# A change to a kernel

A Trainium2 kernel in raw Bass. Each change is traced through the code before it is run; then its result is given, and at the end why.

## The inputs

From the reference program:

~~~python
kernel_name = 'mk_dlrm_tower_d1_rec_r8_f79c23'
~~~

The reference program's inputs, by name, type and shape:

~~~text
r_dense_features: float32 [2048, 128]
ids: int32 [2048, 26]
tbl_0: float32 [1000, 128]
tbl_1: float32 [12500, 128]
tbl_2: float32 [1000, 128]
tbl_3: float32 [125000, 128]
tbl_4: float32 [1250, 128]
tbl_5: float32 [1000, 128]
tbl_6: float32 [12500, 128]
tbl_7: float32 [12500, 128]
tbl_8: float32 [1000, 128]
tbl_9: float32 [1250, 128]
tbl_10: float32 [1250, 128]
tbl_11: float32 [1000, 128]
tbl_12: float32 [1000, 128]
tbl_13: float32 [1250, 128]
tbl_14: float32 [12500, 128]
tbl_15: float32 [1000, 128]
tbl_16: float32 [12500, 128]
tbl_17: float32 [1000, 128]
tbl_18: float32 [12500, 128]
tbl_19: float32 [12500, 128]
tbl_20: float32 [1000, 128]
tbl_21: float32 [1000, 128]
tbl_22: float32 [1250, 128]
tbl_23: float32 [1000, 128]
tbl_24: float32 [1250, 128]
tbl_25: float32 [1000, 128]
W_top1: float32 [607, 512]
b_top1: float32 [512]
W_top2: float32 [512, 256]
b_top2: float32 [256]
W_top3: float32 [256, 1]
~~~

## The kernel

This version passes the check below.

~~~python
import numpy as np
import concourse.bass as bass
from concourse import mybir
from contextlib import ExitStack
BATCH, DIM, TABLES = 2048, 128, 26
VOCAB = [1000, 12500, 1000, 125000, 1250, 1000, 12500, 12500, 1000, 1250, 1250, 1000, 1000, 1250,
         12500, 1000, 12500, 1000, 12500, 12500, 1000, 1000, 1250, 1000, 1250, 1000]
FEATURES = TABLES + 1
PAIRS = FEATURES * (FEATURES - 1) // 2
HIDDEN1, HIDDEN2 = 512, 256
LOOKUPS = 11
LOOKED_UP = [t for t in range(TABLES) if VOCAB[t] == 1000][:LOOKUPS]
GATHERED = [t for t in range(TABLES) if t not in LOOKED_UP]
ORDER = [t + 1 for t in LOOKED_UP] + [t + 1 for t in GATHERED] + [0]
SIDE = FEATURES - 1
BAND = 5
BLOCK, SEGMENTS, SEGMENT, GAP = 256, 3, 86, 2
def pair_list():
    pairs = []
    for r0 in range(0, SIDE - 1, BAND):
        pairs += [(r, s) for r in range(r0, r0 + BAND) for s in range(r0 + BAND - 1, SIDE)]
    pairs.append((SIDE - 1, SIDE - 1))
    for i in range(BAND - 1):
        pairs += [(r0 + i, s) for r0 in range(0, SIDE - 1, BAND) for s in range(r0 + i, r0 + BAND - 1)]
    return pairs
def pair_rows():
    rows = []
    for r, s in pair_list():
        a, b = sorted((ORDER[r], ORDER[s + 1]))
        rows.append(DIM + a * FEATURES - a * (a + 1) // 2 + (b - a - 1))
    assert len(set(rows)) == PAIRS
    return rows
def dlrm_tower(nc, dense, ids_gathered, ids_looked_up, tables, w1_dense, w1_pairs, b1, w2, b2, w3, out):
    fp32, fp32r = mybir.dt.float32, mybir.dt.float32r
    i32, i16, u32 = mybir.dt.int32, mybir.dt.int16, mybir.dt.uint32
    ALU, ACT = mybir.AluOpType, mybir.ActivationFunctionType
    TILE = 128
    TILES = BATCH // TILE
    BLOCKS = BATCH // BLOCK
    BY_ROWS = list(range(LOOKUPS, FEATURES))
    GROUPS = -(-len(BY_ROWS) // 4)
    GROUP = [BY_ROWS[len(BY_ROWS) * e // GROUPS:len(BY_ROWS) * (e + 1) // GROUPS] for e in range(GROUPS)]
    ROW_SLOTS = 2 * GROUPS - 1
    CHUNKS = 8
    HALF = 16
    KCH = [128, 128, PAIRS - 256, DIM]
    N1, N2 = HIDDEN1 // 128, HIDDEN2 // 128
    HOTS, HOT_PITCH = 8, SEGMENTS * SEGMENT + 2
    RAW, LIDS = 6, 4
    LOOKS = BLOCKS * LOOKUPS
    timed = []
    def at(time, *step):
        timed.append((time, len(timed), step))
    def look_time(k, h):
        b, i = divmod(k, LOOKUPS)
        return b - 1 + (i + h / 2 + (0.2 if b > 0 else 0.0)) / LOOKUPS
    for i in range(LOOKUPS):
        at(look_time(i - RAW, 0) - 0.002 if i >= RAW else -2.0 + i / 100, "load", i)
        at(look_time(i - 1, 0) - 0.001 if i >= 1 else -1.5, "split", i)
    for k in range(LOOKS):
        at(look_time(k - LIDS, 1) + 0.002 if k >= LIDS else -1.995 + k / 100, "lids", k)
        for h in range(2):
            at(look_time(k - 1, h) + 0.001 if k >= 1 else -1.4 + h / 10, "hots", k, h)
            at(look_time(k, h), "look", k, h)
    def embed_time(t, e):
        return (t / 2 - 0.7 if t >= 2 else (-0.3, 0.02)[t]) + 0.06 * e
    for t in range(TILES):
        for e in range(GROUPS):
            at(embed_time(t, e), "embed", t, e)
        before = (t + 1) * GROUPS - 1 - ROW_SLOTS
        at(embed_time(*divmod(before, GROUPS)) + 0.001 if before >= 0 else -1.9, "drow", t)
        for n in (2 * t, 2 * t + 1):
            for h in range(2):
                at(t / 2 + 0.10 + 0.2 * (n % 2) + 0.1 * h, "gram", n, h)
        at(t / 2 + 0.5, "pairs", t)
    for j in range(6):
        at(0.05 + 0.13 * j, "weights", j)
    for u in range(BLOCKS):
        late = u == BLOCKS - 1
        for c in range(2):
            at(u + 1.06 + 0.02 * c, "z", u, c)
        for n in range(N1):
            at(u + 1.13 + 0.09 * n, "l1", u, n)
        for n in range(N2):
            at(u + 1.54 + 0.09 * n, "l2", u, n)
        at(u + 1.74, "l3", u)
    STEPS = [step for _, _, step in sorted(timed)]
    def pair_of_looks(k):
        first = k - k % LOOKUPS % 2
        return first, first + 1 if first % LOOKUPS < LOOKUPS - 1 else first
    emb_bank_of, emb_before = {}, {}
    last_step = [None] * 3
    through = [-3, -2, -1]
    for now, s in enumerate(STEPS):
        if s[0] == "embed" or (s[0] == "look" and s[2] == 0 and pair_of_looks(s[1])[0] == s[1]):
            i = through.index(min(through))
            assert through[i] < now
            emb_bank_of[s], emb_before[s] = i, last_step[i]
            last_step[i] = s if s[0] == "embed" else ("look", pair_of_looks(s[1])[1], 1)
            through[i] = STEPS.index(last_step[i])
    mlp_uses = [s for s in STEPS if s[0] in ("z", "l1", "l2", "l3")]
    mlp_use = {s: i for i, s in enumerate(mlp_uses)}
    placed = {s: i + 1 for i, s in enumerate(s for s in STEPS if s[0] == "embed" or (
        s[0] == "look" and s[2] == 1 and pair_of_looks(s[1])[1] == s[1]))}
    over_raw = [s for s in placed if s[1] >= (LOOKUPS if s[0] == "look" else 2)][0]
    ctx = ExitStack()
    with ctx:
        def sb(name, shape, dt=fp32):
            return ctx.enter_context(nc.sbuf_tensor(name, shape, dt))
        def sem(name):
            return ctx.enter_context(nc.semaphore(name))
        def banks(name, n):
            return [ctx.enter_context(nc.psum_tensor(f"{name}{i}", [128, 512], fp32)) for i in range(n)]
        ident = sb("ident", [128, 128])
        emb_at = nc.sbuf_base
        emb = sb("emb", [128, 2 * BLOCK, FEATURES])
        raw = nc.alloc_sbuf_tensor_at("raw", [128, RAW, CHUNKS * DIM], fp32, offset=emb_at + BLOCK * FEATURES * 4)
        room_at = nc.sbuf_base
        room = sb("room", [128, 2 * (N1 + 3) * BLOCK])
        h1h = nc.alloc_sbuf_tensor_at("h1h", [128, N1, BLOCK], fp32r, offset=room_at)
        h1l = nc.alloc_sbuf_tensor_at("h1l", [128, N1, BLOCK], fp32r, offset=room_at + N1 * BLOCK * 4)
        zh_at = room_at + 2 * N1 * BLOCK * 4
        zh = nc.alloc_sbuf_tensor_at("zh", [128, 3, BLOCK], fp32r, offset=zh_at)
        zl = nc.alloc_sbuf_tensor_at("zl", [128, 3, BLOCK], fp32r, offset=zh_at + 3 * BLOCK * 4)
        h2 = nc.alloc_sbuf_tensor_at("h2", [128, N2, BLOCK], fp32, offset=zh_at)
        w1_stage = nc.alloc_sbuf_tensor_at("w1_stage", [128, 5, HIDDEN1], fp32, offset=room_at)
        w2_stage = nc.alloc_sbuf_tensor_at("w2_stage", [128, N1, HIDDEN2], fp32, offset=room_at + 5 * HIDDEN1 * 4)
        rows = sb("rows", [128, ROW_SLOTS, 4, DIM])
        table_hl = sb("table_hl", [128, LOOKUPS, 2, CHUNKS * DIM], fp32r)
        hot = sb("hot", [128, HOTS, HOT_PITCH], fp32r)
        lids = sb("lids", [128, LIDS, SEGMENTS, SEGMENT + GAP], i16)
        dense_h = sb("dense_h", [128, 2, BLOCK], fp32r)
        dense_l = sb("dense_l", [128, 2, BLOCK], fp32r)
        w1h = sb("w1h", [128, 4, HIDDEN1], fp32r)
        w1l = sb("w1l", [128, 4, HIDDEN1], fp32r)
        w2h = sb("w2h", [128, N1, HIDDEN2], fp32r)
        w2l = sb("w2l", [128, N1, HIDDEN2], fp32r)
        pairs = sb("pairs", [128, 2, PAIRS])
        gram_sb = sb("gram_sb", [128, SIDE, 32])
        turned = sb("turned", [128, SIDE, 32])
        gather_ids = sb("gather_ids", [128, TILES, len(GATHERED)], i32)
        w3_sb = sb("w3_sb", [128, N2])
        b1_sb = sb("b1_sb", [128, N1])
        b2_sb = sb("b2_sb", [128, N2])
        row_number = sb("row_number", [128, CHUNKS])
        row_number_i = sb("row_number_i", [128, CHUNKS], i32)
        y_rows = sb("y_rows", [128, TILE])
        emb_ps = banks("emb_ps", 3)
        mix_ps = banks("mix_ps", 2)
        mlp_ps = banks("mlp_ps", 3)
        first_ids_in, ids_in = sem("first_ids_in"), sem("ids_in")
        rows_in = [sem(f"rows_in{s}") for s in range(ROW_SLOTS)]
        dense_in = [sem(f"dense_in{s}") for s in range(2)]
        raw_in = [sem(f"raw_in{s}") for s in range(RAW)]
        lids_in = [sem(f"lids_in{s}") for s in range(LIDS)]
        weights_in = sem("weights_in")
        y_out = sem("y_out")
        zeroed, const_ready = sem("zeroed"), sem("const_ready")
        hot_used = sem("hot_used")
        embeds_done = sem("embeds_done")
        grams_done = sem("grams_done")
        mlp_full = sem("mlp_full")
        table_high = sem("table_high")
        emb_placed = sem("emb_placed")
        gram_out = sem("gram_out")
        pairs_done = sem("pairs_done")
        z_high = sem("z_high")
        h1_high = sem("h1_high")
        h2_ready = sem("h2_ready")
        y_ready = sem("y_ready")
        w_high = sem("w_high")
        stage_zeroed, w1_sum = sem("stage_zeroed"), sem("w1_sum")
        mix_zeroed = sem("mix_zeroed")
        table_low = sem("table_low")
        hot_ready = sem("hot_ready")
        turn_done = sem("turn_done")
        dense_low = sem("dense_low")
        z_low = sem("z_low")
        h1_low = sem("h1_low")
        w_low = sem("w_low")
        block = ctx.enter_context(nc.Block())
        def wait(engine, semaphore, count):
            if count > 0:
                engine.wait_ge(semaphore, count)
        def run(parts):
            for what, *n in STEPS:
                if what in parts:
                    parts[what](*n)
        def emb_bank(use):
            return emb_ps[emb_bank_of[use]]
        def mlp_bank(use):
            return mlp_ps[mlp_use[use] % 3]
        def wait_emb_bank(engine, use):
            before = emb_before[use]
            if before is not None:
                what, n, e = before
                if what == "embed" and e == GROUPS - 1:
                    engine.wait_ge(dense_low, n + 1)
                else:
                    engine.wait_ge(emb_placed, placed[before])
        def wait_mlp_bank(engine, use):
            if mlp_use[use] >= 3:
                what, u, *n = mlp_uses[mlp_use[use] - 3]
                if what == "z":
                    engine.wait_ge(z_low, 2 * u + n[0] + 1)
                elif what == "l1":
                    engine.wait_ge(h1_low, N1 * u + n[0] + 1)
                elif what == "l2":
                    engine.wait_ge(h2_ready, N2 * u + n[0] + 1)
                else:
                    engine.wait_ge(y_ready, u + 1)
        def samples(t):
            return slice(t % 4 * TILE, t % 4 * TILE + TILE)
        def dense_part(dense_x, t):
            return dense_x[:, t // 2 % 2, t % 2 * TILE:t % 2 * TILE + TILE]
        def z_part(z_x, bank, c):
            if c == 0:
                return z_x[:, 0:2, :], bank[:, :].rearrange("p (c s) -> p c s", c=2)
            return z_x[0:KCH[2], 2, :], bank[0:KCH[2], 0:BLOCK]
        @block.sync
        def _(sp):
            def load(i):
                wait(sp, table_low, i - RAW + 1)
                sp.dma_start(raw[:, i % RAW, :], tables[LOOKED_UP[i]].rearrange("(p c) d -> p (c d)", c=CHUNKS)) \
                    .then_inc(raw_in[i % RAW], 16)
                if i == 2:
                    sp.dma_start(gather_ids[:, 1:TILES, :], ids_gathered[:, 1:TILES, :]).then_inc(ids_in, 16)
            def load_lids(k):
                wait(sp, hot_ready, CHUNKS * (k - LIDS + 1))
                b, i = divmod(k, LOOKUPS)
                sp.dma_start(lids[:, k % LIDS, :, :].rearrange("p g s -> p (g s)"),
                             ids_looked_up[i, b:b + 1, :].to_broadcast([128, SEGMENTS * (SEGMENT + GAP)])) \
                    .then_inc(lids_in[k % LIDS], 16)
            def drow(t):
                use = t * GROUPS + GROUPS - 1
                wait(sp, embeds_done, use - ROW_SLOTS + 1)
                sp.dma_start(rows[:, use % ROW_SLOTS, len(GROUP[-1]) - 1, :], dense[t * TILE:(t + 1) * TILE, :]) \
                    .then_inc(dense_in[t % 2], 16)
            def weights(j):
                if j > 0:
                    return
                sp.dma_start(w1_stage[:, 0, :], w1_pairs[0:128, :]).then_inc(weights_in, 16)
                sp.dma_start(w1_stage[:, 1, :], w1_pairs[128:256, :]).then_inc(weights_in, 16)
                sp.wait_ge(stage_zeroed, 1)
                sp.dma_start(w1_stage[0:KCH[2], 2, :], w1_pairs[256:PAIRS, :]).then_inc(weights_in, 16)
                sp.dma_start(w1_stage[:, 3, :], w1_dense[0:DIM, :]).then_inc(weights_in, 16)
                sp.dma_start(w1_stage[:, 4, :], w1_dense[DIM:2 * DIM, :]).then_inc(weights_in, 16)
                sp.dma_start(w2_stage[:, :, :], w2.rearrange("(c p) n -> p c n", p=128)).then_inc(weights_in, 16)
                sp.dma_start(w3_sb[:, :], w3).then_inc(weights_in, 16)
                sp.dma_start(b1_sb[:, :], b1).then_inc(weights_in, 16)
                sp.dma_start(b2_sb[:, :], b2).then_inc(weights_in, 16)
            sp.dma_start(gather_ids[:, 0, :], ids_gathered[:, 0, :]).then_inc(first_ids_in, 16)
            run({"load": load, "lids": load_lids, "drow": drow, "weights": weights})
        @block.gpsimd
        def _(pool):
            pool.memset(ident[:, :], 0.0).then_inc(zeroed, 1)
            pool.iota(row_number_i[:, :], pattern=[[1, CHUNKS]], base=0, channel_multiplier=CHUNKS) \
                .then_inc(zeroed, 1)
            pool.wait_ge(zeroed, 2)
            pool.affine_select(out=ident[:, :], in_=ident[:, :], compare_op=ALU.not_equal, fill=1.0,
                               base=0, pattern=[[-1, 128]], channel_multiplier=1).then_inc(const_ready, 1)
            pool.tensor_copy(row_number[:, :], row_number_i[:, :]).then_inc(const_ready, 1)
            pool.wait_ge(first_ids_in, 16)
            for t in range(TILES):
                if t == 1:
                    pool.wait_ge(ids_in, 16)
                for e in range(GROUPS):
                    use = t * GROUPS + e
                    wait(pool, embeds_done, use - ROW_SLOTS + 1)
                    for q, f in enumerate(GROUP[e]):
                        g = f - LOOKUPS
                        if g < len(GATHERED):
                            pool.indirect_dma_start(
                                out=rows[:, use % ROW_SLOTS, q, :], out_offset=None, in_=tables[GATHERED[g]],
                                in_offset=bass.IndirectOffsetOnAxis(ap=gather_ids[:, t, g:g + 1], axis=0),
                            ).then_inc(rows_in[use % ROW_SLOTS], 16)
        def rows_landed(t, e):
            use = t * GROUPS + e
            return 16 * sum(len(GROUP[n % GROUPS]) - (n % GROUPS == GROUPS - 1)
                            for n in range(use % ROW_SLOTS, use + 1, ROW_SLOTS))
        @block.tensor
        def _(pe):
            def look(k, h):
                first, _ = pair_of_looks(k)
                use, i = ("look", first, 0), k % LOOKUPS
                bank = emb_bank(use)[:, BLOCK * (k - first):BLOCK * (k - first) + BLOCK]
                if h == 0:
                    if k == first:
                        wait_emb_bank(pe, use)
                    if k < LOOKUPS:
                        pe.wait_ge(table_low, k + 1)
                for c in range(h * CHUNKS // 2, (h + 1) * CHUNKS // 2):
                    n = k * CHUNKS + c
                    pe.wait_ge(hot_ready, n + 1)
                    cols = slice(DIM * c, DIM * c + DIM)
                    pe.matmul(bank, table_hl[:, i, 0, cols], hot[:, n % HOTS, 0:BLOCK], start=(c == 0), stop=False)
                    pe.matmul(bank, table_hl[:, i, 1, cols], hot[:, n % HOTS, 0:BLOCK],
                              start=False, stop=(c == CHUNKS - 1)).then_inc(hot_used, 1)
            def embed(t, e):
                use, n = ("embed", t, e), t * GROUPS + e
                pe.wait_ge(rows_in[n % ROW_SLOTS], rows_landed(t, e))
                if e == GROUPS - 1:
                    pe.wait_ge(dense_in[t % 2], 16 * (t // 2 + 1))
                wait_emb_bank(pe, use)
                for q in range(len(GROUP[e])):
                    last = pe.transpose(emb_bank(use)[:, 128 * q:128 * q + 128], rows[:, n % ROW_SLOTS, q, :], ident[:, :])
                last.then_inc(embeds_done, 1)
            def gram(n, h):
                t, side = n // 2, n % 2
                bank = mix_ps[n % 2]
                if h == 0:
                    if side == 0:
                        b = t // 2
                        pe.wait_ge(emb_placed, max(
                            [placed["look", pair_of_looks(k)[1], 1] for k in range(b * LOOKUPS, (b + 1) * LOOKUPS)] +
                            [placed["embed", t, e] for e in range(GROUPS)]))
                    wait(pe, gram_out, n - 1)
                for q in range(h * HALF // 2, (h + 1) * HALF // 2):
                    for j in range(4):
                        s = t % 4 * TILE + 32 * j + HALF * side + q
                        last = pe.matmul(bank[32 * j:32 * j + SIDE, SIDE * q:SIDE * q + SIDE],
                                         emb[:, s, 1:FEATURES], emb[:, s, 0:SIDE], start=True, stop=True)
                if h == 1:
                    last.then_inc(grams_done, 1)
            def z(u, c):
                use = ("z", u, c)
                if c == 0:
                    pe.wait_ge(pairs_done, 2 * u + 2)
                wait_mlp_bank(pe, use)
                for d in ((0, 1), (2,))[c]:
                    for t in range(2):
                        at_col = BLOCK * (d % 2) + TILE * t
                        last = pe.transpose(mlp_bank(use)[0:KCH[d], at_col:at_col + TILE],
                                            pairs[:, t, 128 * d:128 * d + KCH[d]], ident[:, :])
                last.then_inc(mlp_full, 1)
            def l1(u, n):
                use = ("l1", u, n)
                bank, cols = mlp_bank(use)[:, 0:BLOCK], slice(128 * n, 128 * n + 128)
                if u == 0 and n == 0:
                    pe.wait_ge(w_low, 6)
                wait_mlp_bank(pe, use)
                for c in (3, 0, 1, 2):
                    if c == 3:
                        high, low = dense_h[:, u % 2, :], dense_l[:, u % 2, :]
                        pe.wait_ge(dense_low, 2 * u + 2)
                    else:
                        high, low = zh[0:KCH[c], c, :], zl[0:KCH[c], c, :]
                        pe.wait_ge(z_low, 2 * u + c // 2 + 1)
                    k = KCH[c]
                    pe.matmul(bank, w1h[0:k, c, cols], high, start=(c == 3), stop=False)
                    pe.matmul(bank, w1l[0:k, c, cols], high, start=False, stop=False)
                    last = pe.matmul(bank, w1h[0:k, c, cols], low, start=False, stop=(c == 2))
                last.then_inc(mlp_full, 1)
            def l2(u, n):
                use = ("l2", u, n)
                bank, cols = mlp_bank(use)[:, 0:BLOCK], slice(128 * n, 128 * n + 128)
                wait_mlp_bank(pe, use)
                for c in range(N1):
                    pe.wait_ge(h1_low, N1 * u + c + 1)
                    pe.matmul(bank, w2h[:, c, cols], h1h[:, c, :], start=(c == 0), stop=False)
                    pe.matmul(bank, w2l[:, c, cols], h1h[:, c, :], start=False, stop=False)
                    last = pe.matmul(bank, w2h[:, c, cols], h1l[:, c, :], start=False, stop=(c == N1 - 1))
                last.then_inc(mlp_full, 1)
            def l3(u):
                use = ("l3", u)
                wait_mlp_bank(pe, use)
                pe.wait_ge(h2_ready, N2 * (u + 1))
                for c in range(N2):
                    for t in range(2):
                        last = pe.matmul(mlp_bank(use)[32 * t:32 * t + 1, 0:TILE], w3_sb[:, c:c + 1],
                                         h2[:, c, TILE * t:TILE * t + TILE], start=(c == 0), stop=(c == N2 - 1))
                last.then_inc(mlp_full, 1)
            pe.wait_ge(const_ready, 2)
            pe.wait_ge(mix_zeroed, 2)
            run({"look": look, "embed": embed, "gram": gram, "z": z, "l1": l1, "l2": l2, "l3": l3})
        @block.scalar
        def _(act):
            def split(i):
                act.wait_ge(raw_in[i % RAW], 16 * (i // RAW + 1))
                act.activation(table_hl[:, i, 0, :], raw[:, i % RAW, :], ACT.Copy).then_inc(table_high, 1)
            def place(step, to, bank):
                if step == over_raw:
                    act.wait_ge(table_low, LOOKUPS)
                act.activation(to, bank, ACT.Copy).then_inc(emb_placed, 1)
            def look(k, h):
                first, last = pair_of_looks(k)
                if h == 0 or k < last:
                    return
                n, i, half = last - first + 1, first % LOOKUPS, k // LOOKUPS % 2 * BLOCK
                act.wait_ge(hot_used, CHUNKS * (k + 1))
                place(("look", k, 1), emb[:, half:half + BLOCK, i:i + n],
                      emb_bank(("look", first, 0))[:, 0:BLOCK * n].rearrange("p (k s) -> p s k", k=n))
            def embed(t, e):
                use = ("embed", t, e)
                bank, n = emb_bank(use), len(GROUP[e])
                act.wait_ge(embeds_done, GROUPS * t + e + 1)
                if e == GROUPS - 1:
                    act.activation(dense_part(dense_h, t), bank[:, 128 * n - 128:128 * n], ACT.Copy)
                place(use, emb[:, samples(t), GROUP[e][0]:GROUP[e][0] + n],
                      bank[:, 0:128 * n].rearrange("p (k s) -> p s k", k=n))
            def gram(n, h):
                if h == 0:
                    return
                t, side = n // 2, n % 2
                act.wait_ge(grams_done, n + 1)
                if side == 0:
                    wait(act, turn_done, t)
                act.activation(gram_sb[:, :, HALF * side:HALF * side + HALF].rearrange("p r q -> p q r"),
                               mix_ps[n % 2][:, 0:SIDE * HALF].rearrange("p (q r) -> p q r", r=SIDE), ACT.Copy) \
                    .then_inc(gram_out, 1)
            def pair_copies(t):
                act.wait_ge(turn_done, t + 1)
                if t >= 2:
                    act.wait_ge(mlp_full, mlp_use["z", t // 2 - 1, 1] + 1)
                col = 0
                for r0 in range(0, SIDE - 1, BAND):
                    wide = SIDE - (r0 + BAND - 1)
                    act.activation(pairs[:, t % 2, col:col + BAND * wide].rearrange("p (r s) -> p r s", r=BAND),
                                   turned[:, r0:r0 + BAND, r0 + BAND - 1:SIDE], ACT.Copy)
                    col += BAND * wide
                act.activation(pairs[:, t % 2, col:col + 1], turned[:, SIDE - 1, SIDE - 1:SIDE], ACT.Copy)
                col += 1
                for i in range(BAND - 1):
                    wide = BAND - 1 - i
                    last = act.activation(
                        pairs[:, t % 2, col:col + BAND * wide].rearrange("p (k s) -> p k s", k=BAND),
                        bass.AP(turned, 33 * i, [[SIDE * 32, 128], [33 * BAND, BAND], [1, wide]]), ACT.Copy)
                    col += BAND * wide
                assert col == PAIRS
                last.then_inc(pairs_done, 1)
            def z(u, c):
                act.wait_ge(mlp_full, mlp_use["z", u, c] + 1)
                if u == 0 and c == 0:
                    act.wait_ge(w_low, 6)
                high, bank = z_part(zh, mlp_bank(("z", u, c)), c)
                act.activation(high, bank, ACT.Copy).then_inc(z_high, 1)
            def l1(u, n):
                bank = mlp_bank(("l1", u, n))[:, 0:BLOCK]
                act.wait_ge(mlp_full, mlp_use["l1", u, n] + 1)
                act.activation(h1h[:, n, :], bank, ACT.Relu, bias=b1_sb[:, n:n + 1])
                act.activation(bank, bank, ACT.Relu, bias=b1_sb[:, n:n + 1]).then_inc(h1_high, 1)
            def l2(u, n):
                use = ("l2", u, n)
                act.wait_ge(mlp_full, mlp_use[use] + 1)
                act.activation(h2[:, n, :], mlp_bank(use)[:, 0:BLOCK], ACT.Relu,
                               bias=b2_sb[:, n:n + 1]).then_inc(h2_ready, 1)
            def l3(u):
                use = ("l3", u)
                act.wait_ge(mlp_full, mlp_use[use] + 1)
                wait(act, y_out, 16 * u)
                act.activation(y_rows[:, :], mlp_bank(use)[:, 0:TILE], ACT.Copy).then_inc(y_ready, 1)
                act.wait_ge(y_ready, u + 1)
                act.dma_start(out[u * BLOCK:(u + 1) * BLOCK, :].rearrange("(t s) o -> t (s o)", t=2),
                              y_rows[0:64:32, :]).then_inc(y_out, 16)
            def weights(j):
                act.wait_ge(weights_in, 16 * 9)
                if j == 3:
                    act.wait_ge(w1_sum, 1)
                if j < 4:
                    act.activation(w1h[:, j, :], w1_stage[:, j, :], ACT.Copy).then_inc(w_high, 1)
                else:
                    half = slice(2 * (j - 4), 2 * (j - 4) + 2)
                    act.activation(w2h[:, half, :], w2_stage[:, half, :], ACT.Copy).then_inc(w_high, 1)
            run({"split": split, "look": look, "embed": embed, "gram": gram, "pairs": pair_copies, "z": z,
                 "l1": l1, "l2": l2, "l3": l3, "weights": weights})
            act.wait_ge(y_out, 16 * BLOCKS)
        @block.vector
        def _(dve):
            def split(i):
                dve.wait_ge(table_high, i + 1)
                dve.tensor_tensor(table_hl[:, i, 1, :], raw[:, i % RAW, :], table_hl[:, i, 0, :].bitcast(fp32),
                                  ALU.subtract).then_inc(table_low, 1)
            def hots(k, h):
                if h == 0:
                    dve.wait_ge(lids_in[k % LIDS], 16 * (k // LIDS + 1))
                for c in range(h * CHUNKS // 2, (h + 1) * CHUNKS // 2):
                    n = k * CHUNKS + c
                    wait(dve, hot_used, n - HOTS + 1)
                    dve.tensor_scalar(hot[:, n % HOTS, 0:SEGMENTS * SEGMENT], lids[:, k % LIDS, :, 0:SEGMENT],
                                      row_number[:, c:c + 1], None, ALU.is_equal).then_inc(hot_ready, 1)
            def embed(t, e):
                if e < GROUPS - 1:
                    return
                use, n = ("embed", t, e), len(GROUP[e])
                dve.wait_ge(emb_placed, placed[use])
                dve.tensor_tensor(dense_part(dense_l, t), emb_bank(use)[:, 128 * n - 128:128 * n],
                                  dense_part(dense_h, t).bitcast(fp32), ALU.subtract).then_inc(dense_low, 1)
            def gram(n, h):
                if h == 0 or n % 2 == 0:
                    return
                t = n // 2
                dve.wait_ge(gram_out, n + 1)
                wait(dve, pairs_done, t)
                dve.transpose(turned[:, :, :].bitcast(u32), gram_sb[:, :, :].bitcast(u32)).then_inc(turn_done, 1)
            def z(u, c):
                dve.wait_ge(z_high, 2 * u + c + 1)
                low, bank = z_part(zl, mlp_bank(("z", u, c)), c)
                dve.tensor_tensor(low, bank, z_part(zh, mlp_bank(("z", u, c)), c)[0].bitcast(fp32), ALU.subtract) \
                    .then_inc(z_low, 1)
            def l1(u, n):
                dve.wait_ge(h1_high, N1 * u + n + 1)
                dve.tensor_tensor(h1l[:, n, :], mlp_bank(("l1", u, n))[:, 0:BLOCK], h1h[:, n, :].bitcast(fp32),
                                  ALU.subtract).then_inc(h1_low, 1)
            def weights(j):
                if j == 0:
                    dve.wait_ge(weights_in, 16 * 9)
                    dve.tensor_tensor(w1_stage[:, 3, :], w1_stage[:, 3, :], w1_stage[:, 4, :], ALU.add) \
                        .then_inc(w1_sum, 1)
                dve.wait_ge(w_high, j + 1)
                if j < 4:
                    dve.tensor_tensor(w1l[:, j, :], w1_stage[:, j, :], w1h[:, j, :].bitcast(fp32), ALU.subtract) \
                        .then_inc(w_low, 1)
                else:
                    half = slice(2 * (j - 4), 2 * (j - 4) + 2)
                    dve.tensor_tensor(w2l[:, half, :], w2_stage[:, half, :], w2h[:, half, :].bitcast(fp32),
                                      ALU.subtract).then_inc(w_low, 1)
            dve.memset(w1_stage[:, 2, :], 0.0).then_inc(stage_zeroed, 1)
            for bank in mix_ps:
                dve.memset(bank[:, :], 0.0).then_inc(mix_zeroed, 1)
            dve.wait_ge(const_ready, 2)
            run({"split": split, "hots": hots, "embed": embed, "gram": gram, "z": z, "l1": l1, "weights": weights})
def kernel(**inputs):
    import concourse.bacc as bacc
    from concourse.bass_utils import run_bass_kernel_spmd
    ids = np.asarray(inputs["ids"])
    w1 = np.asarray(inputs["W_top1"])
    low_ids = np.ascontiguousarray(ids[:, LOOKED_UP].T).view(np.int16)[:, 0::2].reshape(LOOKUPS, -1, BLOCK)
    low_ids = np.pad(low_ids, ((0, 0), (0, 0), (0, SEGMENTS * SEGMENT - BLOCK)))
    low_ids = np.pad(low_ids.reshape(LOOKUPS, -1, SEGMENTS, SEGMENT), ((0, 0), (0, 0), (0, 0), (0, GAP)))
    arrays = {
        "dense": np.ascontiguousarray(inputs["r_dense_features"]),
        "ids_gathered": np.ascontiguousarray(ids[:, GATHERED].reshape(-1, 128, len(GATHERED)).transpose(1, 0, 2)),
        "ids_looked_up": np.ascontiguousarray(low_ids.reshape(LOOKUPS, -1, SEGMENTS * (SEGMENT + GAP))),
        "w1_dense": np.ascontiguousarray(np.concatenate([w1[:DIM], w1[DIM + PAIRS:]])),
        "w1_pairs": np.ascontiguousarray(w1[pair_rows()]),
        "b1": np.ascontiguousarray(np.asarray(inputs["b_top1"]).reshape(-1, 128).T),
        "w2": np.ascontiguousarray(inputs["W_top2"]),
        "b2": np.ascontiguousarray(np.asarray(inputs["b_top2"]).reshape(-1, 128).T),
        "w3": np.ascontiguousarray(np.asarray(inputs["W_top3"]).reshape(-1, 128).T),
    }
    for t in range(TABLES):
        table = np.asarray(inputs[f"tbl_{t}"])
        fill = 1024 - VOCAB[t] if t in LOOKED_UP else 0
        arrays[f"table{t}"] = np.ascontiguousarray(np.pad(table, ((0, fill), (0, 0))))
    nc = bacc.Bacc("TRN2", target_bir_lowering=False, num_devices=1, dynamic_dma_scratch_size=4096)
    ap = {name: nc.dram_tensor(name, a.shape, mybir.dt.from_np(a.dtype), kind="ExternalInput").ap()
          for name, a in arrays.items()}
    out = nc.dram_tensor("y", (BATCH, 1), mybir.dt.float32, kind="ExternalOutput").ap()
    dlrm_tower(nc, ap["dense"], ap["ids_gathered"], ap["ids_looked_up"],
               [ap[f"table{t}"] for t in range(TABLES)], ap["w1_dense"], ap["w1_pairs"],
               ap["b1"], ap["w2"], ap["b2"], ap["w3"], out)
    return run_bass_kernel_spmd(nc, [arrays], core_ids=[0]).results[0]["y"]
~~~

## The check

Each version is built for the chip and then run in the instruction-level simulator with its race detector on. The run must end, and the outputs must be finite and agree with the reference within bounds. A version can fail by a data race, a semaphore race, a deadlock, NaN or inf, wrong values, a read of memory that it has not written, or a refusal by the build. The simulator fills memory that was never written with NaN and refuses most reads of bytes that still belong to an earlier tile.

## Change 1, to the kernel above

~~~diff
--- before.py
+++ after.py
@@ -8,13 +8,13 @@
 FEATURES = TABLES + 1
 PAIRS = FEATURES * (FEATURES - 1) // 2
 HIDDEN1, HIDDEN2 = 512, 256
-LOOKUPS = 11
+FIRST_LOOKUPS, LOOKUPS = 6, 11
 LOOKED_UP = [t for t in range(TABLES) if VOCAB[t] == 1000][:LOOKUPS]
-GATHERED = [t for t in range(TABLES) if t not in LOOKED_UP]
-ORDER = [t + 1 for t in LOOKED_UP] + [t + 1 for t in GATHERED] + [0]
+ORDER = [t + 1 for t in LOOKED_UP] + [t + 1 for t in range(TABLES) if t not in LOOKED_UP] + [0]
+GATHERED = [f - 1 for f in ORDER[FIRST_LOOKUPS:-1]]
 SIDE = FEATURES - 1
 BAND = 5
-BLOCK, SEGMENTS, SEGMENT, GAP = 256, 3, 86, 2
+BLOCK = 256
 def pair_list():
     pairs = []
     for r0 in range(0, SIDE - 1, BAND):
@@ -37,42 +37,45 @@
     TILE = 128
     TILES = BATCH // TILE
     BLOCKS = BATCH // BLOCK
-    BY_ROWS = list(range(LOOKUPS, FEATURES))
-    GROUPS = -(-len(BY_ROWS) // 4)
-    GROUP = [BY_ROWS[len(BY_ROWS) * e // GROUPS:len(BY_ROWS) * (e + 1) // GROUPS] for e in range(GROUPS)]
-    ROW_SLOTS = 2 * GROUPS - 1
+    def grouped(features):
+        n = -(-len(features) // 4)
+        return [features[len(features) * e // n:len(features) * (e + 1) // n] for e in range(n)]
+    GROUP = [grouped(list(range(FIRST_LOOKUPS if t < BLOCK // TILE else LOOKUPS, FEATURES))) for t in range(TILES)]
+    GROUP_USES = [(t, e) for t in range(TILES) for e in range(len(GROUP[t]))]
+    GROUP_NO = {use: n for n, use in enumerate(GROUP_USES)}
+    ROW_SLOTS = 7
     CHUNKS = 8
-    HALF = 16
+    HALF, BURSTS = 16, 4
     KCH = [128, 128, PAIRS - 256, DIM]
     N1, N2 = HIDDEN1 // 128, HIDDEN2 // 128
-    HOTS, HOT_PITCH = 8, SEGMENTS * SEGMENT + 2
+    HOTS = 8
     RAW, LIDS = 6, 4
-    LOOKS = BLOCKS * LOOKUPS
+    LOOKS = [(b, i) for b in range(BLOCKS) for i in range(LOOKUPS if b else FIRST_LOOKUPS)]
     timed = []
     def at(time, *step):
         timed.append((time, len(timed), step))
     def look_time(k, h):
-        b, i = divmod(k, LOOKUPS)
-        return b - 1 + (i + h / 2 + (0.2 if b > 0 else 0.0)) / LOOKUPS
+        b, i = LOOKS[k]
+        return b - 1 + (i + h / 2) / (LOOKUPS if b else FIRST_LOOKUPS) + (0.02 if b else 0.0)
+    def embed_time(t, e):
+        return (t / 2 - 0.7 if t >= 2 else (-0.2, 0.3)[t]) + 0.06 * e * 4 / len(GROUP[t])
     for i in range(LOOKUPS):
-        at(look_time(i - RAW, 0) - 0.002 if i >= RAW else -2.0 + i / 100, "load", i)
-        at(look_time(i - 1, 0) - 0.001 if i >= 1 else -1.5, "split", i)
-    for k in range(LOOKS):
+        at(-1.6 + 0.1 * i if i >= RAW else -2.0 + i / 100, "load", i)
+        at((-1.5, -1.3)[i] if i < 2 else -1.1 + 0.1 * i, "split", i)
+    for k in range(len(LOOKS)):
         at(look_time(k - LIDS, 1) + 0.002 if k >= LIDS else -1.995 + k / 100, "lids", k)
         for h in range(2):
-            at(look_time(k - 1, h) + 0.001 if k >= 1 else -1.4 + h / 10, "hots", k, h)
+            at(look_time(k - 1, h) + 0.001 if k >= 1 else -1.4 + h / 50, "hots", k, h)
             at(look_time(k, h), "look", k, h)
-    def embed_time(t, e):
-        return (t / 2 - 0.7 if t >= 2 else (-0.3, 0.02)[t]) + 0.06 * e
     for t in range(TILES):
-        for e in range(GROUPS):
+        for e in range(len(GROUP[t])):
             at(embed_time(t, e), "embed", t, e)
-        before = (t + 1) * GROUPS - 1 - ROW_SLOTS
-        at(embed_time(*divmod(before, GROUPS)) + 0.001 if before >= 0 else -1.9, "drow", t)
+        before = GROUP_NO[t, len(GROUP[t]) - 1] - ROW_SLOTS
+        at(embed_time(*GROUP_USES[before]) + 0.001 if before >= 0 else -1.9, "drow", t)
         for n in (2 * t, 2 * t + 1):
-            for h in range(2):
-                at(t / 2 + 0.10 + 0.2 * (n % 2) + 0.1 * h, "gram", n, h)
-        at(t / 2 + 0.5, "pairs", t)
+            for h in range(BURSTS):
+                at(t / 2 + 0.05 + 0.24 * (n % 2) + 0.06 * h + (0.07 if t == 1 else 0.0), "gram", n, h)
+        at(t / 2 + 0.54, "pairs", t)
     for j in range(6):
         at(0.05 + 0.13 * j, "weights", j)
     for u in range(BLOCKS):
@@ -86,8 +89,8 @@
         at(u + 1.74, "l3", u)
     STEPS = [step for _, _, step in sorted(timed)]
     def pair_of_looks(k):
-        first = k - k % LOOKUPS % 2
-        return first, first + 1 if first % LOOKUPS < LOOKUPS - 1 else first
+        first = k - LOOKS[k][1] % 2
+        return first, min(first + 1, k - LOOKS[k][1] + len([1 for b, _ in LOOKS if b == LOOKS[k][0]]) - 1)
     emb_bank_of, emb_before = {}, {}
     last_step = [None] * 3
     through = [-3, -2, -1]
@@ -102,7 +105,7 @@
     mlp_use = {s: i for i, s in enumerate(mlp_uses)}
     placed = {s: i + 1 for i, s in enumerate(s for s in STEPS if s[0] == "embed" or (
         s[0] == "look" and s[2] == 1 and pair_of_looks(s[1])[1] == s[1]))}
-    over_raw = [s for s in placed if s[1] >= (LOOKUPS if s[0] == "look" else 2)][0]
+    over_raw = [s for s in placed if s[1] >= (FIRST_LOOKUPS if s[0] == "look" else 2)][0]
     ctx = ExitStack()
     with ctx:
         def sb(name, shape, dt=fp32):
@@ -127,8 +130,8 @@
         w2_stage = nc.alloc_sbuf_tensor_at("w2_stage", [128, N1, HIDDEN2], fp32, offset=room_at + 5 * HIDDEN1 * 4)
         rows = sb("rows", [128, ROW_SLOTS, 4, DIM])
         table_hl = sb("table_hl", [128, LOOKUPS, 2, CHUNKS * DIM], fp32r)
-        hot = sb("hot", [128, HOTS, HOT_PITCH], fp32r)
-        lids = sb("lids", [128, LIDS, SEGMENTS, SEGMENT + GAP], i16)
+        hot = sb("hot", [128, HOTS, BLOCK], fp32r)
+        lids = sb("lids", [128, LIDS, BLOCK], i16)
         dense_h = sb("dense_h", [128, 2, BLOCK], fp32r)
         dense_l = sb("dense_l", [128, 2, BLOCK], fp32r)
         w1h = sb("w1h", [128, 4, HIDDEN1], fp32r)
@@ -194,7 +197,7 @@
             before = emb_before[use]
             if before is not None:
                 what, n, e = before
-                if what == "embed" and e == GROUPS - 1:
+                if what == "embed" and e == len(GROUP[n]) - 1:
                     engine.wait_ge(dense_low, n + 1)
                 else:
                     engine.wait_ge(emb_placed, placed[before])
@@ -227,14 +230,14 @@
                     sp.dma_start(gather_ids[:, 1:TILES, :], ids_gathered[:, 1:TILES, :]).then_inc(ids_in, 16)
             def load_lids(k):
                 wait(sp, hot_ready, CHUNKS * (k - LIDS + 1))
-                b, i = divmod(k, LOOKUPS)
-                sp.dma_start(lids[:, k % LIDS, :, :].rearrange("p g s -> p (g s)"),
-                             ids_looked_up[i, b:b + 1, :].to_broadcast([128, SEGMENTS * (SEGMENT + GAP)])) \
+                b, i = LOOKS[k]
+                sp.dma_start(lids[:, k % LIDS, :],
+                             ids_looked_up[i:i + 1, b * BLOCK:(b + 1) * BLOCK].to_broadcast([128, BLOCK])) \
                     .then_inc(lids_in[k % LIDS], 16)
             def drow(t):
-                use = t * GROUPS + GROUPS - 1
+                use = GROUP_NO[t, len(GROUP[t]) - 1]
                 wait(sp, embeds_done, use - ROW_SLOTS + 1)
-                sp.dma_start(rows[:, use % ROW_SLOTS, len(GROUP[-1]) - 1, :], dense[t * TILE:(t + 1) * TILE, :]) \
+                sp.dma_start(rows[:, use % ROW_SLOTS, len(GROUP[t][-1]) - 1, :], dense[t * TILE:(t + 1) * TILE, :]) \
                     .then_inc(dense_in[t % 2], 16)
             def weights(j):
                 if j > 0:
@@ -264,45 +267,46 @@
             for t in range(TILES):
                 if t == 1:
                     pool.wait_ge(ids_in, 16)
-                for e in range(GROUPS):
-                    use = t * GROUPS + e
+                for e, group in enumerate(GROUP[t]):
+                    use = GROUP_NO[t, e]
                     wait(pool, embeds_done, use - ROW_SLOTS + 1)
-                    for q, f in enumerate(GROUP[e]):
-                        g = f - LOOKUPS
-                        if g < len(GATHERED):
+                    for q, f in enumerate(group):
+                        if f < FEATURES - 1:
+                            g = f - FIRST_LOOKUPS
                             pool.indirect_dma_start(
                                 out=rows[:, use % ROW_SLOTS, q, :], out_offset=None, in_=tables[GATHERED[g]],
                                 in_offset=bass.IndirectOffsetOnAxis(ap=gather_ids[:, t, g:g + 1], axis=0),
                             ).then_inc(rows_in[use % ROW_SLOTS], 16)
-        def rows_landed(t, e):
-            use = t * GROUPS + e
-            return 16 * sum(len(GROUP[n % GROUPS]) - (n % GROUPS == GROUPS - 1)
-                            for n in range(use % ROW_SLOTS, use + 1, ROW_SLOTS))
+        def rows_landed(use):
+            return 16 * sum(len([f for f in GROUP[t][e] if f < FEATURES - 1])
+                            for t, e in GROUP_USES[use % ROW_SLOTS:use + 1:ROW_SLOTS])
         @block.tensor
         def _(pe):
             def look(k, h):
                 first, _ = pair_of_looks(k)
-                use, i = ("look", first, 0), k % LOOKUPS
+                use, i = ("look", first, 0), LOOKS[k][1]
                 bank = emb_bank(use)[:, BLOCK * (k - first):BLOCK * (k - first) + BLOCK]
                 if h == 0:
                     if k == first:
                         wait_emb_bank(pe, use)
-                    if k < LOOKUPS:
+                    if k < FIRST_LOOKUPS:
                         pe.wait_ge(table_low, k + 1)
+                    elif k == FIRST_LOOKUPS:
+                        pe.wait_ge(table_low, LOOKUPS)
                 for c in range(h * CHUNKS // 2, (h + 1) * CHUNKS // 2):
                     n = k * CHUNKS + c
                     pe.wait_ge(hot_ready, n + 1)
                     cols = slice(DIM * c, DIM * c + DIM)
-                    pe.matmul(bank, table_hl[:, i, 0, cols], hot[:, n % HOTS, 0:BLOCK], start=(c == 0), stop=False)
-                    pe.matmul(bank, table_hl[:, i, 1, cols], hot[:, n % HOTS, 0:BLOCK],
+                    pe.matmul(bank, table_hl[:, i, 0, cols], hot[:, n % HOTS, :], start=(c == 0), stop=False)
+                    pe.matmul(bank, table_hl[:, i, 1, cols], hot[:, n % HOTS, :],
                               start=False, stop=(c == CHUNKS - 1)).then_inc(hot_used, 1)
             def embed(t, e):
-                use, n = ("embed", t, e), t * GROUPS + e
-                pe.wait_ge(rows_in[n % ROW_SLOTS], rows_landed(t, e))
-                if e == GROUPS - 1:
+                use, n = ("embed", t, e), GROUP_NO[t, e]
+                pe.wait_ge(rows_in[n % ROW_SLOTS], rows_landed(n))
+                if e == len(GROUP[t]) - 1:
                     pe.wait_ge(dense_in[t % 2], 16 * (t // 2 + 1))
                 wait_emb_bank(pe, use)
-                for q in range(len(GROUP[e])):
+                for q in range(len(GROUP[t][e])):
                     last = pe.transpose(emb_bank(use)[:, 128 * q:128 * q + 128], rows[:, n % ROW_SLOTS, q, :], ident[:, :])
                 last.then_inc(embeds_done, 1)
             def gram(n, h):
@@ -312,15 +316,15 @@
                     if side == 0:
                         b = t // 2
                         pe.wait_ge(emb_placed, max(
-                            [placed["look", pair_of_looks(k)[1], 1] for k in range(b * LOOKUPS, (b + 1) * LOOKUPS)] +
-                            [placed["embed", t, e] for e in range(GROUPS)]))
+                            [placed["look", pair_of_looks(k)[1], 1] for k in range(len(LOOKS)) if LOOKS[k][0] == b] +
+                            [placed["embed", t, e] for e in range(len(GROUP[t]))]))
                     wait(pe, gram_out, n - 1)
-                for q in range(h * HALF // 2, (h + 1) * HALF // 2):
+                for q in range(h * HALF // BURSTS, (h + 1) * HALF // BURSTS):
                     for j in range(4):
                         s = t % 4 * TILE + 32 * j + HALF * side + q
                         last = pe.matmul(bank[32 * j:32 * j + SIDE, SIDE * q:SIDE * q + SIDE],
                                          emb[:, s, 1:FEATURES], emb[:, s, 0:SIDE], start=True, stop=True)
-                if h == 1:
+                if h == BURSTS - 1:
                     last.then_inc(grams_done, 1)
             def z(u, c):
                 use = ("z", u, c)
@@ -386,20 +390,20 @@
                 first, last = pair_of_looks(k)
                 if h == 0 or k < last:
                     return
-                n, i, half = last - first + 1, first % LOOKUPS, k // LOOKUPS % 2 * BLOCK
+                n, i, half = last - first + 1, LOOKS[first][1], LOOKS[k][0] % 2 * BLOCK
                 act.wait_ge(hot_used, CHUNKS * (k + 1))
                 place(("look", k, 1), emb[:, half:half + BLOCK, i:i + n],
                       emb_bank(("look", first, 0))[:, 0:BLOCK * n].rearrange("p (k s) -> p s k", k=n))
             def embed(t, e):
                 use = ("embed", t, e)
-                bank, n = emb_bank(use), len(GROUP[e])
-                act.wait_ge(embeds_done, GROUPS * t + e + 1)
-                if e == GROUPS - 1:
+                bank, n, first = emb_bank(use), len(GROUP[t][e]), GROUP[t][e][0]
+                act.wait_ge(embeds_done, GROUP_NO[t, e] + 1)
+                if e == len(GROUP[t]) - 1:
                     act.activation(dense_part(dense_h, t), bank[:, 128 * n - 128:128 * n], ACT.Copy)
-                place(use, emb[:, samples(t), GROUP[e][0]:GROUP[e][0] + n],
+                place(use, emb[:, samples(t), first:first + n],
                       bank[:, 0:128 * n].rearrange("p (k s) -> p s k", k=n))
             def gram(n, h):
-                if h == 0:
+                if h < BURSTS - 1:
                     return
                 t, side = n // 2, n % 2
                 act.wait_ge(grams_done, n + 1)
@@ -476,17 +480,17 @@
                 for c in range(h * CHUNKS // 2, (h + 1) * CHUNKS // 2):
                     n = k * CHUNKS + c
                     wait(dve, hot_used, n - HOTS + 1)
-                    dve.tensor_scalar(hot[:, n % HOTS, 0:SEGMENTS * SEGMENT], lids[:, k % LIDS, :, 0:SEGMENT],
+                    dve.tensor_scalar(hot[:, n % HOTS, :], lids[:, k % LIDS, :],
                                       row_number[:, c:c + 1], None, ALU.is_equal).then_inc(hot_ready, 1)
             def embed(t, e):
-                if e < GROUPS - 1:
+                if e < len(GROUP[t]) - 1:
                     return
-                use, n = ("embed", t, e), len(GROUP[e])
+                use, n = ("embed", t, e), len(GROUP[t][e])
                 dve.wait_ge(emb_placed, placed[use])
                 dve.tensor_tensor(dense_part(dense_l, t), emb_bank(use)[:, 128 * n - 128:128 * n],
                                   dense_part(dense_h, t).bitcast(fp32), ALU.subtract).then_inc(dense_low, 1)
             def gram(n, h):
-                if h == 0 or n % 2 == 0:
+                if h < BURSTS - 1 or n % 2 == 0:
                     return
                 t = n // 2
                 dve.wait_ge(gram_out, n + 1)
@@ -524,13 +528,11 @@
     from concourse.bass_utils import run_bass_kernel_spmd
     ids = np.asarray(inputs["ids"])
     w1 = np.asarray(inputs["W_top1"])
-    low_ids = np.ascontiguousarray(ids[:, LOOKED_UP].T).view(np.int16)[:, 0::2].reshape(LOOKUPS, -1, BLOCK)
-    low_ids = np.pad(low_ids, ((0, 0), (0, 0), (0, SEGMENTS * SEGMENT - BLOCK)))
-    low_ids = np.pad(low_ids.reshape(LOOKUPS, -1, SEGMENTS, SEGMENT), ((0, 0), (0, 0), (0, 0), (0, GAP)))
+    low_ids = np.ascontiguousarray(ids[:, LOOKED_UP].T).view(np.int16)[:, 0::2]
     arrays = {
         "dense": np.ascontiguousarray(inputs["r_dense_features"]),
         "ids_gathered": np.ascontiguousarray(ids[:, GATHERED].reshape(-1, 128, len(GATHERED)).transpose(1, 0, 2)),
-        "ids_looked_up": np.ascontiguousarray(low_ids.reshape(LOOKUPS, -1, SEGMENTS * (SEGMENT + GAP))),
+        "ids_looked_up": np.ascontiguousarray(low_ids),
         "w1_dense": np.ascontiguousarray(np.concatenate([w1[:DIM], w1[DIM + PAIRS:]])),
         "w1_pairs": np.ascontiguousarray(w1[pair_rows()]),
         "b1": np.ascontiguousarray(np.asarray(inputs["b_top1"]).reshape(-1, 128).T),
~~~

### Trace

1. The diff, hunk by hunk.
- Constants: `FIRST_LOOKUPS = 6`. `GATHERED` becomes the tables of `ORDER[6:-1]` (20). `BLOCK` loses its segments.
- Grouping: `GROUP[t]` is per tile. `GROUP_USES` and `GROUP_NO` number the uses. `ROW_SLOTS` stays 7. `LOOKS` is a list of (block, i).
- Schedule: `look_time`, `embed_time`, load, split, hots, drow, gram (4 bursts) and pairs get new times.
- `pair_of_looks`, `over_raw`: emb banks and the `raw` overlay under `emb`.
- `hot`, `lids`: plain 256-wide slots.
- Sync, Pool, PE, ACT and DVE bodies: indices for `rows`, `rows_in`, `embeds_done`, `dense_in`, `table_low`, and bursts for `grams_done`.
- Host: `low_ids` stays [11, 2048].

2. Lookup operands. `lids[:, k % LIDS, :]` is [128, 256] i16, filled from `ids_looked_up[i:i+1, b*256:(b+1)*256]` broadcast to 128 partitions. `low_ids` has 11 rows of 2048, so b = 7 ends at 2048. `hot[:, n % HOTS, :]` is written over all 256 columns by `tensor_scalar` and read over the same 256. No column is read unwritten.

3. Pairs of looks. Block 0 has k = 0..5: k = 4 gives first 4, last min(5, 5) = 5. Block 1 starts at k = 6: k = 16 (i = 10) gives first 16, last min(17, 16) = 16. A single-look pair fills 256 columns and ACT reads `BLOCK * n` = 256. This agrees.

4. Table splits. Could a load wait for a later split? Load 6 at -1.0 waits `table_low` 1 (split 0, -1.5). Load 8 at -0.8 waits 3 (split 2, -0.9). Load 10 at -0.6 waits 5 (split 4, -0.7). Each is earlier. Look 5 at -0.167 needs `table_low` 6 (split 5, -0.6). Look 6 at 0.02 waits 11 (split 10, -0.1). No cycle here.

5. The `raw` overlay. Writes to the second half of `emb` start with looks k >= 6 or embeds t >= 2. `over_raw` is the first such placement, and ACT there has `act.wait_ge(table_low, LOOKUPS)`, so all 11 DVE reads of `raw` are done. ACT's own reads are covered by the same wait, since DVE waits on `table_high` before each subtract.

6. Hots ring. `hots(1, 0)` at -0.999 waits `hot_used` 1, from look(0, 0) at -1.0. In general chunk n waits for chunk n-8, which is the previous look. `load_lids(4)` waits `hot_ready` 8, from hots(0, 1) at -1.38. These are consistent.

7. Group sizes. Tiles 0 and 1 have features 6..26, 21 in 6 groups with bounds 0, 3, 7, 10, 14, 17, 21. Tiles from 2 on have 16 features in 4 groups of 4. Uses: t = 0 holds 0..5, t = 1 holds 6..11, t = 2 holds 12..15. Dense is always last in the last group, and `rows_landed` excludes it. Counts match the DMAs.

8. The order of the embeds. Every consumer of `embeds_done` counts in `GROUP_NO` order. Does `STEPS` keep that order? `embed_time(0, e)` runs from -0.2 to 0.0. `embed_time(1, e)` = 0.3 + 0.04e: 0.30, 0.34, 0.38, 0.42, 0.46, 0.50. `embed_time(2, e)` = 2/2 - 0.7 + 0.06e: 0.30 (a hair above 0.3 in floating point), 0.36, 0.42, 0.48. The two tiles interleave. In the old code t = 1 ran 0.02..0.20, ahead of t = 2. The new order on PE and ACT begins (1,0), (2,0), (1,1), (2,1), (1,2).

9. PE's counts. After tile 0, `embeds_done` is 6. (1,0) makes it 7, (2,0) makes it 8, (1,1) makes it 9. Use 12 = (2,0) can be loaded, since Pool waits only for 12-7+1 = 6, so PE does reach these transposes.

10. ACT's waits. `act.wait_ge(embeds_done, GROUP_NO[t, e] + 1)`: (1,0) asks for 7 and passes. (2,0) is next among ACT's embeds and asks for 13. Can PE run on to 13 meanwhile? That depends on the banks.

11. Banks. Before 0.02 the last embeds (0,3), (0,4), (0,5) lie in three different banks: b, a, c. Pair (6,7) at 0.02 takes b, through 0.156. Pair (8,9) at 0.202 takes a, through 0.338. (1,0) takes c. (2,0) takes b, whose last use is pair (6,7). (1,1) at 0.34 takes c, after (1,0), which ACT has placed. (2,1) at 0.36 compares b (0.30), a (0.338), c (0.34) and takes b, whose `emb_before` is (2,0).

12. The cycle. PE in (2,1) runs `engine.wait_ge(emb_placed, placed[before])` for (2,0). Only ACT's placement of (2,0) brings that value, and ACT waits there for `embeds_done` 13. PE has given 9 and is the only incrementer. ACT executes its queue in program order, so no later placement can go ahead. Neither moves. DVE and SP cannot raise either semaphore, and the output is never finished.

13. The same disorder on `rows`. Pool's use 14 goes to slot 0, last held by use 7 = (1,1), and waits `embeds_done` 8. That value comes from (2,0), before (1,1) has read slot 0. The wait therefore does not protect the read: a gather can overwrite those rows beside PE's transposes, and its `rows_in[0]` increments can overlap PE's wait at 112. Whether it shows depends on Pool's pace: four gathers of use 13 lie between, and PE may already have reached 9 when Pool looks. Use 15 (slot 1, last use 8) has the same flaw, but PE never reaches use 8.

14. Remaining places. The gram bursts cover q 0..15 in four fours and increment once at the last. Both its readers use `h < BURSTS - 1` to skip. `drow(2)` writes slot 1 q = 3, which use 8 (three features) does not read.

15. Weighing. The circular wait of step 12 follows from fixed counts and bank choices on every schedule: ACT needs 13, PE stops at 9. The overwrite of step 13 is a real hazard and might be reported earlier, but whether it is seen rests on Pool's timing. The expected first failure is a run that never ends, with a data race on `rows` slot 0 as the main alternative.

Verdict before the run: it deadlocks (chance of passing: 3 in 100).

### Result

The version failed with a data race.

~~~text
RaceCondition: Single-core race (core 0)
WRITE(rows) without proper synchronization with prior op READ(rows) which is PE instruction #269, but this WRITE is only synchronized with PE instructions through #260. The current op is SDMA packets on SWDGE queue 0 (qPoolDynamic) engines 0,1,2,3,4,5,6,7,8,9,10,11,12,13,14,15 (#48 on engine 0).
Prior Instruction I-1484 :  PE Matmult wait:S[emb_placed]>=11 out=[dt.float32@emb_ps2_set:[[512, 128], [1, 128]]] in=[dt.float32@ident_set:[[128, 128], [1, 128]], dt.float32@rows_set:[[3584, 128], [1, 128]]] start_tensor_calc=True stop_tensor_calc=True is_transpose=True tile_size=(128, 128) tile_position=(0, 0) 
Current Instruction I-446 :  PL DMACopy out=[dt.float32@rows_set:[[3584, 128], [1, 128]]] in=[dt.float32@table14_set:[[128, 12500], [1, 128]], dt.int32@gather_ids_set+53:[[320, 128], [1, 1]], R[Pool_last_index_444]] queue=qPoolDynamic mode=Copy oob_is_err=True cce_op=AluOpType.bypass single_packet=False ant_dge_precooked=False  update:S[rows_in0]+=16
~~~

## Trying a fix

Step 13 found it: table14 at `gather_ids`+53 is t = 2, g = 13, hence use 14 in slot 0. PE #269, waiting `emb_placed` 11, is (1,1), use 7; Pool's ordering reaches only #260. A repair that makes PE and ACT run embeds in `GROUP_NO` order also removes step 12's cycle.

~~~diff
--- before.py
+++ after.py
@@ -59,5 +59,5 @@
         return b - 1 + (i + h / 2) / (LOOKUPS if b else FIRST_LOOKUPS) + (0.02 if b else 0.0)
     def embed_time(t, e):
-        return (t / 2 - 0.7 if t >= 2 else (-0.2, 0.3)[t]) + 0.06 * e * 4 / len(GROUP[t])
+        return (t / 2 - 0.7 if t >= 2 else (-0.2, 0.08)[t]) + 0.06 * e * 4 / len(GROUP[t])
     for i in range(LOOKUPS):
         at(-1.6 + 0.1 * i if i >= RAW else -2.0 + i / 100, "load", i)
~~~

Tile 1 now runs from 0.08 to 0.28, after tile 0 ends at 0.0 and before (2,0) at 0.30, so every `embeds_done` count names its own use. Bank choices shift, but each awaited use stays earlier in `STEPS`. The remaining risk is a hidden ordering fault: gram(3, 3) and pairs(1) both fall at 1.04, where insertion order puts gram first provided rounding leaves them equal. A recount of the rounding gives equality. Chance of passing: 92 in 100.

The patched version passed the check.

The run confirms that the patched schedule passes with every embed in `GROUP_NO` order; it was not run on a chip. The patch cures the fault: tile 1 ends at 0.28, before (2,0). It gives up the change's later start of tile 1 at 0.3, which left its gathers more of the schedule to land. Numbering the uses in `STEPS` order, with Pool's gathers issued in that order, would be another place to mend, but (2,3) at 0.48 comes before (1,5) at 0.50, so the waits on `dense_low`, which count tiles, would have to be checked against that order too.

## Why change 1 failed

The deciding rule follows from the code: a counting wait names a use only while the increments come in numbered order. In the passing kernel tile 1's embeds ran from 0.02 to 0.20, and every tile's embeds preceded the next tile's, which protected the rows. A chip would be harmed: DMA and PE are unordered there without a sufficient wait, so rows could be overwritten before being read.

The trace in hindsight. Step 13 found the exact pair but made it depend on timing: "Whether it shows depends on Pool's pace". The printed wait guarantees only 8, and the message judges what the write "is only synchronized with".

Step 15 then ranked the hang first: "The circular wait of step 12 follows from fixed counts". It did not compare when each fault is met. Pool is released at 8, while PE stops only later, in (2,1), after reaching 9. A hang is seen only once nothing more can move, so the race could be raised long before it.

The cycle of steps 10 to 12 still recounts correctly: ACT at (2,0) needs `embeds_done` 13, and PE at (2,1) needs `emb_placed` 12. No run reached it, because the race ended the failing run first. The patched version does not have it, since the same `embed_time` line removes the interleaving.

To carry over. When a change retimes steps whose semaphore waits count uses in numbered order, check that the sorted schedule still runs them in that order. If a wait's count can be met by a different use and nothing else orders the access, treat the access as a race whatever the timing, and rank it above a hang that needs later steps.
